# A change to a kernel

A Trainium2 kernel in Tile. Each change is traced through the code before it is run; then its result is given, and at the end why.

## The inputs

From the reference program:

~~~python
kernel_name = 'mk_prb_d1_jaxref_r8_c0c512'
~~~

The reference program's inputs, by name, type and shape:

~~~text
L0_attn_hidden_states: float32 [2, 512, 512]
L0_attn_qkv_w: float32 [12288, 512]
L0_attn_out_w: float32 [512, 4096]
L0_attn_gate_w: float32 [4096, 512]
L0_attn_norm_w: float32 [4096]
L0_ffn_W_base: float32 [512, 512]
L0_ffn_b_base: float32 [512]
L0_ffn_W_router: float32 [8, 512]
L0_ffn_A: float32 [8, 16, 512]
L0_ffn_B: float32 [8, 512, 16]
~~~

## The kernel

This version passes the check below.

~~~python
from collections import defaultdict
from contextlib import ExitStack
import numpy as np
import concourse.bass as bass
import concourse.tile as tile
from concourse import mybir
from concourse._compat import with_exitstack
from concourse.masks import make_identity
F32 = mybir.dt.float32
AF = mybir.ActivationFunctionType
ALU = mybir.AluOpType
AX = mybir.AxisListType
PSUM = bass.MemoryType.PSUM
DRAM = bass.MemoryType.DRAM
P = 128
B, S, HID = 2, 512, 512
H, D = 32, 128
KC = HID // P
TB = S // P
NT = B * TB
HG = 4
NG = H // HG
NP = H // 2
NE, R = 8, 16
ER = NE * R
SCALING = 32 / R
EPS = 1e-5
LOWEST = -3.0e38
SLOPE = (1 / 2 ** (8 / H)) ** (np.arange(H) + 1.0) * (1.0 - 1 / (32 - 1 + 1e-5) + 1e-5)
BLOCK_DECAY = [float(x) for x in np.exp(-SLOPE * P).astype(np.float32)]
@with_exitstack
def attn_moe_kernel(ctx: ExitStack, tc: tile.TileContext, x, qk_w, v_w, gate_w, out_w, norm_w,
                    decay, base_w, base_b, router_a_w, lora_b, out):
    nc = tc.nc
    dram = ctx.enter_context(tc.tile_pool(name="dram", bufs=1, space=DRAM))
    keep = ctx.enter_context(tc.tile_pool(name="keep", bufs=1))
    ps = ctx.enter_context(tc.tile_pool(name="ps", bufs=1, space=PSUM))
    attention = ctx.enter_context(ExitStack())
    work = attention.enter_context(tc.tile_pool(name="work", bufs=1))
    projections = ctx.enter_context(ExitStack())
    def right(name):
        return projections.enter_context(tc.tile_pool(name=name, bufs=1, side="right"))
    seeded = [ps.tile([P, 512], F32, tag=f"sd{i}", name=f"sd{i}") for i in range(3)]
    banks = {"fr": 2, "sc": 2, "at": 1}
    def bank(tag):
        return ps.tile([P, 512], F32, tag=tag, name=f"ps_{tag}", bufs=banks[tag])
    RING = {"qk": (2, 5), "v": (1, 5), "gate": (1, 3), "scores": (1, 3), "gT": (1, 2), "sq": (1, 1)}
    def ring(tag, shape=None):
        n, bufs = RING[tag]
        return work.tile(shape or [P, n * 512], F32, tag=tag, name=tag, bufs=bufs)
    def mm(o, lhsT, rhs, start, stop):
        nc.tensor.matmul(o, lhsT, rhs, start=start, stop=stop)
    ssq = [keep.tile([P, S], F32, tag=f"ssq{b}", name=f"ssq{b}") for b in range(B)]
    ident = keep.tile([P, P], F32, tag="ident", name="ident")
    ones = keep.tile([P, 1], F32, tag="ones", name="ones")
    nw = keep.tile([P, H], F32, tag="nw", name="nw")
    g_kept = [dram.tile([P, 2, 2, B, S // 2], F32, tag=f"g_kept{p}", name=f"g_kept{p}") for p in range(NP)]
    v_kept, gate_kept = ([dram.tile([P, 2, HG, B, S], F32, tag=f"{n}_kept{i}", name=f"{n}_kept{i}")
                          for i in range(NG // 2)] for n in ("v", "gate"))
    x_kept, x_base = (dram.tile([P, NT, HID], F32, tag=n, name=n) for n in ("x_kept", "x_base"))
    routed = dram.tile([P, NT, NE + ER], F32, tag="routed", name="routed")
    eps = keep.tile([P, 1], F32, tag="eps", name="eps")
    def root(sp, mean_sq, n, name):
        y = sp.tile([P, n], F32, tag=f"{name}y", name=f"{name}y")
        z = sp.tile([P, n], F32, tag=f"{name}z", name=f"{name}z")
        nc.scalar.activation(z, mean_sq, AF.Sqrt, bias=eps)
        return mean_sq, y, z
    def inv_sqrt(mean_sq, y, z):
        nc.vector.reciprocal(y, z)
        nc.vector.scalar_tensor_tensor(z, mean_sq, EPS, y, ALU.add, ALU.mult)
        nc.vector.scalar_tensor_tensor(z, z, -0.5, y, ALU.mult, ALU.mult)
        nc.vector.scalar_tensor_tensor(y, z, 1.5, y, ALU.add, ALU.mult)
        return y
    xs = right("xs")
    aw = right("aw")
    VG = 2 * (NG // 2)
    NSET = VG + NG
    blocks, sums2, operand = {}, {}, {}
    def kind(n):
        return 2 if n >= VG else n % 2
    def load_block(n, fo, ko):
        t = blocks[n, fo, ko] = aw.tile([P, 2, 2, 256], F32, tag="raw", name="raw", bufs=5)
        ks = slice(2 * ko, 2 * ko + 2)
        for i in range(2):
            if kind(n) == 0:
                nc.sync.dma_start(t[:, i], v_w[n - n % 2 + i][:, ks, fo * 256 : (fo + 1) * 256])
            elif kind(n) == 1:
                h = 4 * (n - n % 2) + 4 * i + 2 * fo
                nc.sync.dma_start(t[:, i], gate_w[h : h + 2, :, ks, :].rearrange("f p k d -> p f (k d)"))
            else:
                nc.sync.dma_start(t[:, :, i, :],
                                  qk_w[4 * (n - VG) + 2 * fo + i][:, :, ks, :].rearrange("p u k d -> p u (k d)"))
            yield
    def load_blocks(n, *of):
        for fo, ko in of:
            if (n, fo, ko) not in blocks:
                yield from load_block(n, fo, ko)
    def inner(n, block, fi, ki):
        x_, y_ = (ki, fi) if kind(n) == 0 else (fi, ki)
        return block[:, :, x_, y_ * P : (y_ + 1) * P]
    def encode(n, q):
        def outer(k, a, b, op):
            t = sums2[n, k] = aw.tile([P, 2, 2, 256], F32, tag="s", name="s", bufs=3)
            nc.gpsimd.tensor_tensor(t, a, b, op)
        b = {(i, j): blocks.get((n, i, j)) for i in range(2) for j in range(2)}
        if q == 6:
            outer(1, b[1, 0], b[1, 1], ALU.add)
            yield
            outer(2, sums2[n, 1], b[0, 0], ALU.subtract)
            yield
        elif q == 7:
            outer(3, b[0, 0], b[1, 0], ALU.subtract)
        elif q == 3:
            t = sums2[n, 4] = sums2[n, 2]
            nc.gpsimd.tensor_tensor(t, b[0, 1], t, ALU.subtract)
        for _ in range(1 if q == 6 else 3):
            yield
        block = {1: b[0, 0], 2: b[0, 1], 3: sums2.get((n, 4)), 4: b[1, 1], 5: sums2.get((n, 1)),
                 6: sums2.get((n, 2)), 7: sums2.get((n, 3))}[q]
        a11, a12, a21, a22 = (inner(n, block, i, j) for i in range(2) for j in range(2))
        e = aw.tile([P, 4, 2, P], F32, tag="e", name="e", bufs=3)
        nc.gpsimd.tensor_tensor(e[:, 0], a21, a22, ALU.add)
        yield
        nc.gpsimd.tensor_tensor(e[:, 1], e[:, 0], a11, ALU.subtract)
        yield
        nc.gpsimd.tensor_tensor(e[:, 2], a11, a21, ALU.subtract)
        yield
        nc.gpsimd.tensor_tensor(e[:, 3], a12, e[:, 1], ALU.subtract)
        operand[n, q] = {1: a11, 2: a12, 3: e[:, 3], 4: a22, 5: e[:, 0], 6: e[:, 1], 7: e[:, 2]}
    rounds = []
    for n in range(NSET):
        start = {0: [(0, 1), (1, 1), (0, 6)], 1: [(0, 4), (1, 6)]}.get(n, [(n, 1), (n - 1, 4), (n, 6)])
        rounds += start + [(n, q) for q in (2, 5, 7, 3)]
    rounds.append((NSET - 1, 4))
    xnT = xs.tile([P, KC, S], F32, tag="xnT", name="xnT")
    b22 = xs.tile([P, 2, S], F32, tag="b22", name="b22")
    xsum = [xs.tile([P, 2, S], F32, tag=f"xsum{i}", name=f"xsum{i}") for i in range(4)]
    xt = [xs.tile([P, 4, S // 2], F32, tag=f"xt{q}", name=f"xt{q}") for q in range(1, 8)]
    b11, b21 = xnT[:, 0:2], xnT[:, 2:4]
    b12 = ring("qk", [P, 2, S])
    with tc.tile_pool(name="setup", bufs=1, side="right") as sp:
        x_sb = [sp.tile([P, HID], F32, tag=f"x{t}", name=f"x{t}") for t in range(NT)]
        nc.gpsimd.memset(eps, EPS)
        make_identity(nc, ident)
        nc.gpsimd.memset(ones, 1.0)
        wra = sp.tile([P, KC, NE + ER], F32, tag="wra", name="wra")
        wbase = sp.tile([P, KC, HID], F32, tag="wbase", name="wbase")
        for t in range(NT):
            nc.sync.dma_start(x_sb[t], x[t * P : (t + 1) * P, :])
            if t == 3:
                nc.sync.dma_start(wra, router_a_w)
            if t == 5:
                nc.sync.dma_start(wbase, base_w)
        for _ in load_block(0, 0, 0):
            pass
        for _ in load_block(1, 0, 0):
            pass
        nc.sync.dma_start(nw, norm_w)
        def tokens(t, c):
            b, tt = divmod(t, TB)
            of = slice(tt * P, (tt + 1) * P)
            return xnT[:, c, of] if b == 0 else b12[:, c, of] if c < 2 else b22[:, c - 2, of]
        ra_sb = sp.tile([P, NT, NE + ER], F32, tag="ra_sb", name="ra_sb")
        stats = sp.tile([P, NT, 6], F32, tag="stats", name="stats")
        mv = sp.tile([P, NT, 2], F32, tag="mv", name="mv")
        groups = ((0,), (1,), (2,), (3, 4), (5, 6), (7,))
        roots = {}
        def statistics(t):
            nc.vector.bn_stats(stats[:, t, :], x_sb[t])
            nc.vector.bn_aggr(mv[:, t, :], stats[:, t, :])
            for g, ts in enumerate(groups):
                if t == ts[-1]:
                    roots[g] = root(sp, mv[:, ts[0] : t + 1, 1], len(ts), f"ln{g}")
        def transpose(t, xn):
            b, tt = divmod(t, TB)
            of = slice(tt * P, (tt + 1) * P)
            tp = bank("fr")
            for c in range(KC):
                nc.tensor.transpose(tp[:, c * P : (c + 1) * P], xn[:, c * P : (c + 1) * P], ident)
            tp = tp.rearrange("p (c s) -> p c s", c=KC)
            if b == 0:
                nc.scalar.copy(xnT[:, :, of], tp)
            else:
                nc.scalar.copy(b12[:, :, of], tp[:, 0:2])
                nc.scalar.copy(b22[:, :, of], tp[:, 2:4])
        def router(t):
            ra = bank("sc")
            for c in range(KC):
                mm(ra[:, : NE + ER], tokens(t, c), wra[:, c, :], c == 0, c == KC - 1)
            nc.scalar.copy(ra_sb[:, t, :], ra[:, : NE + ER])
        def base():
            for t in range(NT):
                bp = seeded[t % 3]
                for c in range(KC):
                    mm(bp, tokens(t, c), wbase[:, c, :], c == 0, c == KC - 1)
                    if c == KC - 1:
                        o = ring("scores")
                        nc.scalar.copy(o, bp)
                        nc.sync.dma_start(x_base[:, t, :], o)
                    yield
        chunks = base()
        with tc.manual_schedule(engines={getattr(mybir.EngineType, e) for e in ("PE", "Activation", "DVE", "Pool", "SP")}):
            statistics(0)
            statistics(1)
            for g, ts in enumerate(groups):
                rstd = inv_sqrt(*roots[g])
                xns = []
                for i, t in enumerate(ts):
                    xn = ring("gate")
                    (nc.vector if t < NT - 1 else nc.gpsimd).tensor_scalar(
                        xn, x_sb[t], mv[:, t, 0:1], rstd[:, i : i + 1], ALU.subtract, ALU.mult)
                    xns.append(xn)
                for t in range(2 * g, 2 * g + 2) if 0 < g < 4 else ():
                    statistics(t)
                for t, xn in zip(ts, xns):
                    transpose(t, xn)
                    if t:
                        router(t - 1)
                    if t > 1:
                        next(chunks)
            router(NT - 1)
            nc.sync.dma_start(routed, ra_sb)
            for _ in load_blocks(0, (1, 0), (1, 1), (0, 1)):
                pass
            for i in range(2):
                for _ in encode(*rounds[i]):
                    pass
            nc.gpsimd.tensor_scalar(nw, nw, 0.5, None, ALU.mult)
            for _ in chunks:
                pass
            xo = dict(zip(range(1, 8), (b11, b21, b22, xsum[3], xsum[0], xsum[1], xsum[2])))
            HB = S // 2
            for q in (1, 2, 6, 5, 7, 3, 4):
                if q == 6:
                    nc.vector.tensor_tensor(xsum[0], b12, b11, ALU.subtract)
                    nc.vector.tensor_tensor(xsum[1], b22, xsum[0], ALU.subtract)
                    nc.vector.tensor_tensor(xsum[2], b22, b12, ALU.subtract)
                    nc.vector.tensor_tensor(xsum[3], b21, xsum[1], ALU.subtract)
                i11, i12, i21, i22 = (xo[q][:, c, j * HB : (j + 1) * HB] for c in range(2) for j in range(2))
                t = xt[q - 1]
                nc.vector.tensor_tensor(t[:, 0], i12, i11, ALU.subtract)
                nc.vector.tensor_tensor(t[:, 1], i22, t[:, 0], ALU.subtract)
                nc.vector.tensor_tensor(t[:, 2], i22, i12, ALU.subtract)
                nc.vector.tensor_tensor(t[:, 3], i21, t[:, 1], ALU.subtract)
    last_products = ctx.enter_context(ExitStack())
    aw2 = last_products.enter_context(tc.tile_pool(name="aw2", bufs=1, side="right"))
    state_of = {}
    outer_sums = {}
    def temp(tag):
        return aw2.tile([P, 512], F32, tag=tag, name=tag, bufs=1 if tag.endswith("2") else 2)
    def inner_product(o, r, i, first):
        n, q = rounds[r]
        a = operand[n, q][i]
        x_ = {1: xo[q][:, 0, :HB], 2: xo[q][:, 1, :HB], 3: xo[q][:, 1, HB:], 4: xt[q - 1][:, 3],
              5: xt[q - 1][:, 0], 6: xt[q - 1][:, 1], 7: xt[q - 1][:, 2]}[i]
        for u in range(2):
            if kind(n) == 0:
                nc.tensor.matmul(o.rearrange("p (g j d) -> p j g d", g=2, j=2)[:, u], x_[:, u * P : (u + 1) * P],
                                 a, start=first and u == 0, stop=True, skip_group_check=True)
            else:
                nc.tensor.matmul(o[:, u * HB : (u + 1) * HB], a[:, u], x_, start=first and u == 0, stop=True,
                                 skip_group_check=True)
    ADDED = {1: [(None, "x1")], 6: [("x1", "u2")], 5: [("u2", "u4")], 7: [("u2", "u3"), ("u4", (1, 1))],
             2: [("x1", (0, 0))], 3: [("u4", (0, 1))], 4: [("u3", (1, 0))]}
    qk, masks = {}, {}
    def load_mask(head):
        mask = work.tile([P, 2, P], F32, tag="mask", name="mask", bufs=4)
        nc.sync.dma_start(mask[:, 0, :], decay[head][:, :P])
        nc.sync.dma_start(mask[:, 1, :], decay[head][P - 1, P : 2 * P].partition_broadcast(P))
        return mask
    def place(n, fo, to, ij):
        fi, ti = divmod(ij, 2)
        if kind(n) < 2:
            return ring("v")
        item = 4 * (n - VG) + 2 * fo + fi, to
        if item not in qk:
            qk[item] = ring("qk", [P, 2, S])
            masks[item] = load_mask(item[0])
        return qk[item][:, :, ti * HB : (ti + 1) * HB]
    def result(n, fo, to, ij, v):
        fi, ti = divmod(ij, 2)
        if kind(n) == 1:
            nc.scalar.activation(v, v, AF.Tanh, scale=0.5)
        else:
            nc.scalar.activation(v, v, AF.Silu)
        if kind(n) < 2:
            kept = (v_kept, gate_kept)[kind(n)][n // 2]
            nc.sync.dma_start(kept[:, :, 2 * fo + fi, to, ti * HB : (ti + 1) * HB],
                              v.rearrange("p (u y) -> p u y", u=2))
        elif ij in (1, 2):
            complete((4 * (n - VG) + 2 * fo + fi, to))
    def after(r, i):
        n, q = rounds[r]
        st = state_of[r]
        adds = ADDED[q]
        def put(ij, v, more, in_sbuf=False):
            for (_, to), t in zip(adds, more):
                new = isinstance(to, str)
                o = outer_sums[n, to][ij] if new else place(n, *to, ij)
                def halves(t):
                    return t.rearrange("p (u y) -> p u y", u=2) if len(o.shape) == 3 else t
                if t is None:
                    nc.scalar.copy(o, v)
                else:
                    engine = nc.gpsimd if new and in_sbuf else nc.vector
                    engine.tensor_tensor(o, halves(v), halves(t), ALU.add)
                if not new:
                    result(n, *to, ij, o)
        def addends(ij):
            return [outer_sums[n, src][ij] if src else None for src, _ in adds]
        def taken(tag, v, ij):
            got = []
            for j, t in enumerate(addends(ij)):
                o = temp(tag + "2" * j)
                if t is None:
                    nc.scalar.copy(o, v)
                else:
                    nc.vector.tensor_tensor(o, v, t, ALU.add)
                got.append(o)
            return got
        if i == 1:
            st["pb"] = seeded[0]
            nc.scalar.copy(st["pb"], st["pa"])
        elif i == 5:
            if len(adds) == 1:
                st["y"] = taken("y", st["pc"], 3)
            else:
                st["y"] = temp("y")
                nc.scalar.copy(st["y"], st["pc"])
        elif i == 2:
            put(0, st["pa"], addends(0))
        elif i == 6:
            st["pd"] = seeded[1 + r % 2]
            nc.scalar.copy(st["pd"], st["pb"])
            st["w"] = taken("w", st["pb"], 1)
        elif i == 3:
            put(1, st["pc"], st["w"])
        elif i == 7:
            if len(adds) == 1:
                put(3, st["pd"], st["y"])
            else:
                c = temp("w2")
                nc.vector.tensor_tensor(c, st["pd"], st["y"], ALU.add)
                put(3, c, addends(3), in_sbuf=True)
        elif i == 4:
            put(2, st["pd"], addends(2))
    moe = {}
    def route():
        f = work.tile([P, 4, NT, NE], F32, tag="squares", name="squares", bufs=2)
        g = work.tile([P, 8, NT], F32, tag="kd", name="kd", bufs=2)
        lg, prio, hit1, hit2 = (f[:, i] for i in range(4))
        c1, m2, c2, w1, w2 = (g[:, i] for i in range(5))
        hl = moe["hl"] = ring("qk", [P, NT, NE, R])
        nc.sync.dma_start(lg, routed[:, :, :NE])
        nc.sync.dma_start(hl, routed[:, :, NE:].rearrange("p t (e r) -> p t e r", e=NE))
        for e in range(NE):
            nc.gpsimd.memset(prio[:, :, e : e + 1], float(NE - e))
        def wide(v):
            return v.unsqueeze(2).to_broadcast([P, NT, NE])
        def largest(m, c, hit):
            nc.vector.tensor_reduce(m, lg, AX.X, ALU.max)
            nc.vector.tensor_tensor(hit, lg, wide(m), ALU.is_equal)
            nc.vector.tensor_tensor(hit, hit, prio, ALU.mult)
            nc.vector.tensor_reduce(c, hit, AX.X, ALU.max)
            nc.vector.tensor_tensor(hit, hit, wide(c), ALU.is_equal)
        m1 = temp("w")[:, :NT]
        largest(m1, c1, hit1)
        nc.vector.scalar_tensor_tensor(lg, hit1, LOWEST, lg, ALU.mult, ALU.add)
        largest(m2, c2, hit2)
        nc.vector.tensor_tensor(w2, m1, m2, ALU.subtract)
        nc.scalar.activation(w2, w2, AF.Tanh, scale=0.5)
        nc.vector.tensor_scalar(w1, w2, SCALING / 2, SCALING / 2, ALU.mult, ALU.add)
        nc.vector.tensor_scalar(w2, w2, -SCALING / 2, SCALING / 2, ALU.mult, ALU.add)
        nc.vector.tensor_tensor(hit1, hit1, wide(w1), ALU.mult)
        nc.vector.tensor_tensor(hit2, hit2, wide(w2), ALU.mult)
        nc.vector.tensor_tensor(hit1, hit1, hit2, ALU.add)
        hl = hl.rearrange("p t e r -> p (t e) r")
        nc.vector.tensor_tensor(hl, hl, hit1.rearrange("p t e -> p (t e)").unsqueeze(2).to_broadcast([P, NT * NE, R]),
                                ALU.mult)
    def transpose_experts():
        hT = moe["hT"] = ring("qk", [P, NT, P])
        moe["wlb"], moe["bias"] = ring("scores"), ring("scores")
        nc.sync.dma_start(moe["wlb"], lora_b)
        nc.sync.dma_start(moe["bias"], base_b.partition_broadcast(P))
        for q in range(2):
            tp = bank("at")
            for i in range(4):
                nc.tensor.transpose(tp[:, i * P : (i + 1) * P],
                                    moe["hl"][:, q * 4 + i].rearrange("p e r -> p (e r)"), ident)
            nc.scalar.copy(hT[:, 4 * q : 4 * q + 4, :], tp.rearrange("p (t n) -> p t n", t=4))
    def experts(t):
        o, x_ = ring("gate"), ring("gate")
        nc.sync.dma_start(o, x_base[:, t, :])
        nc.sync.dma_start(x_, x[t * P : (t + 1) * P, :])
        nc.gpsimd.tensor_tensor(o, o, moe["bias"], ALU.add)
        nc.gpsimd.tensor_tensor(o, o, x_, ALU.add)
        lp = bank("at")
        mm(lp, moe["hT"][:, t, :], moe["wlb"], True, True)
        nc.vector.tensor_tensor(o, o, lp, ALU.add)
        nc.sync.dma_start(x_kept[:, t, :], o)
    later = defaultdict(list)
    ready = {}
    items = []
    now = [0]
    seen = set()
    def complete(item):
        items.append(item)
        g = running[len(items) - 1] = attend(*item)
        ready[len(items) - 1] = now[0] + 4
        for slots in (1, 2, 3, 6):
            later[now[0] + slots].append(g)
    def attend(head, b):
        s_, u, f = head // 8, head // HG % 2, head % HG
        q, k = qk[head, b][:, 0], qk.pop((head, b))[:, 1]
        mask = masks.pop((head, b))
        v = ring("v")
        nc.sync.dma_start(v, v_kept[s_][:, u, f, b, :])
        yield
        squares = work.tile([P, 4, TB - 1, 32], F32, tag="squares", name="squares", bufs=2)
        nc.vector.transpose(squares.rearrange("p c j d -> p j c d"), k[:, : (TB - 1) * P])
        yield
        kept = dram.tile([P, 4, TB - 1, 32], F32, tag="k_kept", name="k_kept", bufs=3)
        nc.sync.dma_start(kept, squares)
        yield
        kt = work.tile([P, 4, TB - 1, 32], F32, tag="kt", name="kt", bufs=2)
        for c in range(4):
            nc.sync.dma_start(kt[32 * c : 32 * c + 32], kept[:, c].rearrange("(a i) j d -> i a j d", a=4))
        yield
        pc = bank("sc")
        for j in range(TB):
            mm(pc[:, j * P : (j + 1) * P], k[:, j * P : (j + 1) * P], q[:, j * P : (j + 1) * P], True, True)
        sc = ring("scores", [P, TB, P])
        nc.vector.tensor_tensor(sc, pc.rearrange("p (j n) -> p j n", j=TB),
                                mask[:, 0, :].unsqueeze(1).to_broadcast([P, TB, P]), ALU.mult)
        qd = work.tile([P, TB - 1, P], F32, tag="qd", name="qd", bufs=3)
        nc.gpsimd.tensor_tensor(qd, q[:, P:].rearrange("p (j n) -> p j n", j=TB - 1),
                                mask[:, 1, :].unsqueeze(1).to_broadcast([P, TB - 1, P]), ALU.mult)
        gate = ring("gate")
        nc.sync.dma_start(gate, gate_kept[s_][:, u, f, b, :])
        yield
        kd = work.tile([P, TB - 1, P], F32, tag="kd", name="kd", bufs=2)
        nc.scalar.activation(kd.rearrange("p j (a d) -> p a j d", a=4), kt, AF.Copy,
                             scale=mask[:, 0, P - 1 : P])
        yield
        pu = bank("sc")
        for j in range(TB - 1):
            mm(pu[:, j * P : (j + 1) * P], kd[:, j, :], v[:, j * P : (j + 1) * P], True, True)
        state = work.tile([P, TB - 1, D], F32, tag="state", name="state", bufs=2)
        nc.vector.tensor_copy(state[:, 0, :], pu[:, :P])
        for j in range(1, TB - 1):
            nc.vector.scalar_tensor_tensor(state[:, j, :], state[:, j - 1, :], BLOCK_DECAY[head],
                                           pu[:, j * P : (j + 1) * P], ALU.mult, ALU.add)
        yield
        pa = bank("at")
        for j in range(TB):
            o = pa[:, j * P : (j + 1) * P]
            mm(o, v[:, j * P : (j + 1) * P], sc[:, j, :], True, j == 0)
            if j:
                mm(o, state[:, j - 1, :], qd[:, j - 1, :], False, True)
        gT = ring("gT")
        nc.vector.scalar_tensor_tensor(gT, gate, 1.0, pa, ALU.add, ALU.mult)
        if b not in seen:
            seen.add(b)
            nc.scalar.activation(ssq[b], pa, AF.Square)
        else:
            sq = ring("sq")
            nc.scalar.activation(sq, pa, AF.Square)
            nc.gpsimd.tensor_tensor(ssq[b], ssq[b], sq, ALU.add)
        yield
        nc.sync.dma_start(g_kept[head // 2][:, :, head % 2, b, :], gT.rearrange("p (f s) -> p f s", f=2))
        yield
    running = {}
    ITEMS = H * B
    def stages():
        for i in range(ITEMS + 2):
            if i < ITEMS:
                while i not in ready or ready[i] > now[0]:
                    yield None
            if 1 <= i <= ITEMS:
                next(running[i - 1])
            if i < ITEMS:
                yield False
                next(running[i])
                yield True
            if 1 <= i <= ITEMS:
                yield False
                next(running[i - 1])
                yield True
            if i >= 2:
                yield False
                next(running[i - 2])
                later[now[0] + 2].append(running[i - 2])
                yield True
    stage = stages()
    HT, HO = S // 2, HID // 2
    w_o, gated, gsum, wsum = {}, {}, {}, {}
    FIRST, LAST = (1, 6, 5, 7), (2, 3, 4)
    def load_out_w(p, w):
        g, h = divmod(2 * p, HG)
        nc.sync.dma_start(w, out_w[g][:, h : h + 2, :])
        w_o[p] = w
    def scale_out_w(p):
        for j in range(2):
            w = w_o[p][:, j, :]
            nc.scalar.activation(w, w, AF.Copy, scale=nw[:, 2 * p + j : 2 * p + j + 1])
    def load_gated(f, p, a=None):
        if a is None:
            a = gated_pool.tile([P, 2, B, HT], F32, tag="gated", name="gated", bufs=4)
        nc.sync.dma_start(a, g_kept[p][:, f])
        gated[f, p] = a
    def operand_parts(f, p, s, t, engine=nc.vector):
        gsum[f, p], wsum[f, p] = s, t
        a, w = gated[f, p], w_o[p]
        b11, b12, b21, b22 = w[:, 0, :HO], w[:, 0, HO:], w[:, 1, :HO], w[:, 1, HO:]
        for i, (l, r, op, l2, r2) in enumerate((
                (a[:, 0, 1], a[:, 1, 1], ALU.add, b12, b11), (s[:, 0], a[:, 0, 0], ALU.subtract, b22, t[:, 0]),
                (a[:, 0, 0], a[:, 0, 1], ALU.subtract, b22, b12), (a[:, 1, 0], s[:, 1], ALU.subtract, b21, t[:, 1]))):
            engine.tensor_tensor(s[:, i], l, r, op)
            nc.gpsimd.tensor_tensor(t[:, i], l2, r2, ALU.subtract)
            yield
    def operands(f, p, where, bufs=3):
        return operand_parts(f, p, where.tile([P, 4, HT], F32, tag="gsum", name="gsum", bufs=bufs),
                             where.tile([P, 4, HO], F32, tag="wsum", name="wsum", bufs=bufs))
    def out_product(f, p, n, sums, only=None):
        a, w = gated[f, p], w_o[p]
        if n in (1, 2):
            l, r = a[:, n - 1, 0], w[:, n - 1, :HO]
        else:
            s, t = gsum[f, p], wsum[f, p]
            l, r = {3: (s[:, 3], w[:, 1, HO:]), 4: (a[:, 1, 1], t[:, 3]), 5: (s[:, 0], t[:, 0]),
                    6: (s[:, 1], t[:, 1]), 7: (s[:, 2], t[:, 2])}[n]
        for i in range(2):
            if only in (None, i):
                nc.tensor.matmul(sums[n][:, i * HO : (i + 1) * HO], l[:, i * P : (i + 1) * P], r,
                                 start=p == 0 and i == 0, stop=p == NP - 1, skip_group_check=True)
    EARLY = 4
    sums = [{}, {}]
    early = iter([(0, 1), (1, 1), (0, 5), (0, 6), (2, 1), (0, 7)] + [(i, n) for i in (1, 2) for n in (5, 6, 7)] +
                 [(3, n) for n in (1, 5, 6, 7)])
    ENDS = {-28: ("w", 0, "raw"), -25: ("g", 0, "raw"), -22: ("w", 1, "raw"), -18: ("g", 1, "raw"),
            -16: ("scale", 0), -10: ("sums", 0), -9: ("scale", 1), -8: ("sums", 0), -7: ("w", 2, "s"),
            -6: ("sums", 0), -4: ("sums", 0), -3: ("g", 2, "e"), -1: ("scale", 2), 3: ("sums", 1), 4: ("sums", 1),
            5: ("sums", 1), 6: ("sums", 1)}
    RINGS = {"raw": 5, "s": 3, "e": 3}
    parts = {}
    def end_buffer(tag, shape):
        return aw.tile([P] + shape, F32, tag=tag, name=tag, bufs=RINGS[tag])
    def begin_output(k):
        what, p, *tag = ENDS.get(k, (None, None))
        if what == "w":
            load_out_w(p, end_buffer(*tag, [2, HID]))
        elif what == "g":
            load_gated(0, p, end_buffer(*tag, [2, B, HT]))
        elif what == "scale":
            scale_out_w(p)
        elif what == "sums":
            if p not in parts:
                parts[p] = operand_parts(0, p, end_buffer("s", [4, HT]), end_buffer("e", [4, HO]),
                                         nc.vector if p else nc.gpsimd)
            next(parts[p])
    def early_product():
        e = next(early, None)
        if e:
            out_product(0, *e, sums[0])
    SLOTS = ((0, 1), (0, 5), (1, 7), (0, 2), (0, 6), (0, 3), (1, 4))
    credit = 0.0
    in_order = ctx.enter_context(ExitStack())
    for k in range(7 * len(rounds) + 7):
        now[0] = k
        r0, m = divmod(k, 7)
        if m == 0:
            if r0 < len(rounds) and rounds[r0] == (VG, 1):
                in_order.enter_context(tc.manual_schedule(engines={getattr(mybir.EngineType, e) for e in (
                    "PE", "Activation", "DVE", "Pool", "SP")}))
            if r0 == 2:
                route()
            if r0 == 5:
                transpose_experts()
            if r0 in range(8, 8 + 3 * NT, 3):
                experts((r0 - 8) // 3)
            if r0 + 2 < len(rounds):
                coming = encode(*rounds[r0 + 2])
            if r0 < len(rounds):
                n, q = rounds[r0]
                state_of[r0] = {}
                for _, to in ADDED[q]:
                    if to == "u3":
                        outer_sums[n, to] = outer_sums[n, "u2"]
                    elif isinstance(to, str):
                        if (n, q) == (1, 1):
                            t = [ring("qk", [P, 2, 512]) for _ in range(2)]
                            outer_sums[n, to] = [t[ij // 2][:, ij % 2] for ij in range(4)]
                        else:
                            t = aw2.tile([P, 4, 512], F32, tag="sum", name="sum", bufs=3)
                            outer_sums[n, to] = [t[:, ij] for ij in range(4)]
                weights = load_blocks(n + 1, *{5: ((0, 0),), 7: ((1, 0), (1, 1)), 3: ((0, 1),)}.get(q, ())
                                      if n + 1 < NSET else ())
        if m % 2 == 0:
            next(weights, None)
        for g in later.pop(k, ()):
            next(g)
        begin_output(k - 7 * len(rounds))
        if r0 == len(rounds) and SLOTS[m][0] == 0:
            if m == 0:
                sums[0].update({1: bank("fr"), 6: bank("fr"), 5: seeded[0], 7: seeded[1]})
            early_product()
        begun = None
        if items:
            credit = min(credit + 24 / 49, 1.5)
            if credit >= 1:
                begun = next(stage)
        back, i = SLOTS[m]
        r = r0 - back
        if 0 <= r < len(rounds):
            st = state_of[r]
            if i in (1, 5):
                st["pa" if i == 1 else "pc"] = bank("fr" if kind(rounds[r][0]) == 2 or i == 1 else "sc")
            inner_product(st[{1: "pa", 2: "pa", 5: "pc", 3: "pc", 6: "pb", 7: "pd", 4: "pd"}[i]], r, i, i in (1, 5))
            after(r, i)
        if r0 + 2 < len(rounds):
            next(coming, None)
        if begun is False:
            next(stage)
            credit -= 1
    last_products.close()
    early_pool = last_products.enter_context(tc.tile_pool(name="early", bufs=1, side="right"))
    more = (_ for p in range(2, EARLY) for _ in operands(0, p, early_pool, 2))
    def early_buffer(p, shape):
        return early_pool.tile([P] + shape, F32, tag=f"{shape[0]}x{shape[1]}of{p}", name="early")
    def pass_on():
        for k in sorted(later):
            for g in later.pop(k):
                next(g)
    last = later.pop(max(later))
    pass_on()
    now[0] += 4
    for left, _ in enumerate(begun for begun in stage if begun):
        if left == 0:
            load_out_w(3, early_buffer(3, [2, HID]))
            load_gated(0, 3, early_buffer(3, [2 * B, HT]).rearrange("p (h b) t -> p h b t", h=2))
        elif left == 3:
            for g in last:
                next(g)
            load_gated(0, 4, end_buffer("raw", [2, B, HT]))
        if left == 5:
            scale_out_w(3)
        elif left in (6, 7):
            load_out_w(left - 2, early_buffer(left - 1, [2, HID]))
        for _ in range({4: 0, 5: 0, 6: 2, 7: 2}.get(left, 1)):
            next(more, None)
        early_product()
        if left:
            pass_on()
    pass_on()
    for _ in more:
        pass
    for _ in range(4 * EARLY):
        early_product()
    in_order.close()
    attention.close()
    gated_pool = ctx.enter_context(tc.tile_pool(name="gated_pool", bufs=1))
    pr = bank("at")
    sums[0][2], sums[0][3], sums[0][4] = bank("sc"), bank("sc"), seeded[2]
    def next_out_w(p, where):
        load_out_w(p, where.tile([P, 2, HID], F32, tag=f"wo{p}", name="wo"))
        scale_out_w(p)
    for p in (4, 5):
        scale_out_w(p)
    for i in range(EARLY):
        for n in LAST:
            out_product(0, i, n, sums[0])
        if i == 2:
            for b in range(B):
                for tt in range(TB):
                    mm(pr[:, b * TB + tt : b * TB + tt + 1], ssq[b][:, tt * P : (tt + 1) * P], ones, True, True)
            mean_sq = gated_pool.tile([P, B * TB], F32, tag="mean_sq", name="mean_sq")
            nc.vector.tensor_scalar(mean_sq, pr[:, : B * TB], 1.0 / (H * D), None, ALU.mult)
            rms = inv_sqrt(*root(gated_pool, mean_sq, B * TB, "rms"))
    todo = [(0, p) for p in range(EARLY, NP)] + [(1, p) for p in range(NP)]
    HELD = 3
    def finish(f, n, b, half, u, v):
        y = late.tile([P, 2, HO], F32, tag=f"y{n}", name=f"y{n}")
        for i in range(2):
            t = b * TB + 2 * f + i
            nc.vector.scalar_tensor_tensor(y[:, i], u[:, i * HO : (i + 1) * HO], rms[:, t : t + 1],
                                           x_back[:, t, half * HO : (half + 1) * HO], ALU.mult, ALU.add)
        for i in range(2):
            t = b * TB + 2 * f + i
            nc.vector.scalar_tensor_tensor(y[:, i], v[:, i * HO : (i + 1) * HO], rms[:, t : t + 1],
                                           y[:, i], ALU.mult, ALU.add)
            nc.sync.dma_start(out[t * P : (t + 1) * P, half * HO : (half + 1) * HO], y[:, i])
    def whole(n):
        return late.tile([P, 2 * HO], F32, tag=n, name=n)
    def first_results(f):
        m = sums[f]
        p1, p5, u2, u3, u4 = (whole(n) for n in ("p1", "p5", "u2", "u3", "u4"))
        nc.scalar.copy(p1, m[1])
        nc.vector.tensor_tensor(u2, m[6], p1, ALU.add)
        nc.scalar.copy(p5, m[5])
        nc.vector.tensor_tensor(u3, m[7], u2, ALU.add)
        nc.vector.tensor_tensor(u4, u2, p5, ALU.add)
        return p1, p5, u3, u4
    for i, (f, p) in enumerate(todo):
        if (f, p) == (0, 6):
            last_products.close()
            projections.close()
            late = right("late")
            x_back = late.tile([P, NT, HID], F32, tag="x_back", name="x_back")
            nc.sync.dma_start(x_back, x_kept)
        if i + 1 < len(todo):
            load_gated(*todo[i + 1])
        coming = NP * f + p + 2
        if coming < NP + EARLY:
            next_out_w(coming % NP, gated_pool if coming < 8 else late)
        if (f, p) == (1, 0):
            sums[1][1] = bank("at")
            sums[1][6], sums[1][5], sums[1][7], sums[1][4] = bank("fr"), bank("fr"), seeded[0], seeded[1]
            sums[1][2], sums[1][3] = bank("sc"), bank("sc")
        for _ in operands(f, p, gated_pool):
            pass
        for n in FIRST + (LAST if f == 0 or p < NP - HELD else ()):
            out_product(f, p, n, sums[f])
        if (f, p) == (0, NP - 1):
            p1, p5, u3, u4 = first_results(0)
            finish(0, 1, 0, 0, p1, sums[0][2])
            finish(0, 2, 0, 1, u4, sums[0][3])
            finish(0, 3, 1, 0, u3, sums[0][4])
            finish(0, 4, 1, 1, u3, p5)
    for n in LAST:
        for i in range(2):
            for p in range(NP - HELD, NP):
                out_product(1, p, n, sums[1], i)
        if n == 2:
            p1, p5, u3, u4 = first_results(1)
            finish(1, 4, 1, 1, u3, p5)
            finish(1, 1, 0, 0, p1, sums[1][2])
        else:
            finish(1, n, *((0, 1, u4) if n == 3 else (1, 0, u3)), sums[1][n])
def _decay():
    base = 1.0 / 2.0 ** (8.0 / H)
    slope = base ** (np.arange(H) + 1.0) * (1.0 - 1 / (32 - 1 + 1e-5) + 1e-5)
    dist = np.arange(S)[None, :] - np.arange(P)[:, None]
    table = np.where(dist >= 0, np.exp(-slope[:, None, None] * np.maximum(dist, 0)), 0.0)
    return table.astype(np.float32)
def _chunked(w):
    return w.reshape(w.shape[0], KC, P).transpose(2, 1, 0)
def kernel(**inputs):
    import concourse.bacc as bacc
    from concourse.bass_utils import run_bass_kernel_spmd
    a = {n.removeprefix("L0_"): np.asarray(v) for n, v in inputs.items()}
    qkv = a["attn_qkv_w"].reshape(H, 3, D, KC, P)
    router_a = np.concatenate([a["ffn_W_router"], a["ffn_A"].reshape(ER, HID)], axis=0)
    laid = {
        "x": a["attn_hidden_states"].reshape(B * S, HID),
        "qk_w": qkv[:, :2].transpose(0, 4, 1, 3, 2),
        "v_w": qkv[:, 2].reshape(NG, HG, D, KC, P).transpose(0, 4, 3, 1, 2).reshape(NG, P, KC, HG * D),
        "gate_w": a["attn_gate_w"].reshape(H, D, KC, P).transpose(0, 3, 2, 1),
        "out_w": a["attn_out_w"].reshape(HID, NG, HG, D).transpose(1, 3, 2, 0),
        "norm_w": a["attn_norm_w"].reshape(H, D).transpose(1, 0),
        "decay": _decay(),
        "base_w": _chunked(a["ffn_W_base"]),
        "base_b": a["ffn_b_base"],
        "router_a_w": _chunked(router_a),
        "lora_b": a["ffn_B"].transpose(0, 2, 1).reshape(ER, HID),
    }
    nc = bacc.Bacc("TRN2", target_bir_lowering=False, num_devices=1)
    arrays, args = {}, []
    for name, v in laid.items():
        v = np.ascontiguousarray(v)
        arrays[f"in_{name}"] = v
        args.append(nc.dram_tensor(f"in_{name}", v.shape, mybir.dt.from_np(v.dtype), kind="ExternalInput").ap())
    args.append(nc.dram_tensor("out_0", (B * S, HID), F32, kind="ExternalOutput").ap())
    with tile.TileContext(nc) as tc:
        attn_moe_kernel(tc, *args)
    r = run_bass_kernel_spmd(nc, [arrays], core_ids=[0])
    return r.results[0]["out_0"].reshape(B, S, HID)
~~~

## The check

Each version is built for the chip and then run in the instruction-level simulator with its race detector on. The run must end, and the outputs must be finite and agree with the reference within bounds. A version can fail by a data race, a semaphore race, a deadlock, NaN or inf, wrong values, a read of memory that it has not written, or a refusal by the build. The simulator fills memory that was never written with NaN and refuses most reads of bytes that still belong to an earlier tile. Tile gives a tile its slot at its first write; tiles of one tag take their slots in the order in which the code first writes them, while other ready work may be reordered; a deadlock over slots is found when the kernel is built.

## Change 1, to the kernel above

~~~diff
--- before.py
+++ after.py
@@ -52,7 +52,6 @@
         nc.tensor.matmul(o, lhsT, rhs, start=start, stop=stop)
     ssq = [keep.tile([P, S], F32, tag=f"ssq{b}", name=f"ssq{b}") for b in range(B)]
     ident = keep.tile([P, P], F32, tag="ident", name="ident")
-    ones = keep.tile([P, 1], F32, tag="ones", name="ones")
     nw = keep.tile([P, H], F32, tag="nw", name="nw")
     g_kept = [dram.tile([P, 2, 2, B, S // 2], F32, tag=f"g_kept{p}", name=f"g_kept{p}") for p in range(NP)]
     v_kept, gate_kept = ([dram.tile([P, 2, HG, B, S], F32, tag=f"{n}_kept{i}", name=f"{n}_kept{i}")
@@ -141,8 +140,8 @@
     with tc.tile_pool(name="setup", bufs=1, side="right") as sp:
         x_sb = [sp.tile([P, HID], F32, tag=f"x{t}", name=f"x{t}") for t in range(NT)]
         nc.gpsimd.memset(eps, EPS)
+        nc.scalar.activation(sp.tile([P, 1], F32, tag="first", name="first"), eps, AF.Sqrt)
         make_identity(nc, ident)
-        nc.gpsimd.memset(ones, 1.0)
         wra = sp.tile([P, KC, NE + ER], F32, tag="wra", name="wra")
         wbase = sp.tile([P, KC, HID], F32, tag="wbase", name="wbase")
         for t in range(NT):
@@ -360,20 +359,25 @@
         def largest(m, c, hit):
             nc.vector.tensor_reduce(m, lg, AX.X, ALU.max)
             nc.vector.tensor_tensor(hit, lg, wide(m), ALU.is_equal)
+            yield
             nc.vector.tensor_tensor(hit, hit, prio, ALU.mult)
             nc.vector.tensor_reduce(c, hit, AX.X, ALU.max)
             nc.vector.tensor_tensor(hit, hit, wide(c), ALU.is_equal)
         m1 = temp("w")[:, :NT]
-        largest(m1, c1, hit1)
+        yield from largest(m1, c1, hit1)
+        yield
         nc.vector.scalar_tensor_tensor(lg, hit1, LOWEST, lg, ALU.mult, ALU.add)
-        largest(m2, c2, hit2)
+        yield from largest(m2, c2, hit2)
+        yield
         nc.vector.tensor_tensor(w2, m1, m2, ALU.subtract)
         nc.scalar.activation(w2, w2, AF.Tanh, scale=0.5)
+        yield
         nc.vector.tensor_scalar(w1, w2, SCALING / 2, SCALING / 2, ALU.mult, ALU.add)
         nc.vector.tensor_scalar(w2, w2, -SCALING / 2, SCALING / 2, ALU.mult, ALU.add)
         nc.vector.tensor_tensor(hit1, hit1, wide(w1), ALU.mult)
         nc.vector.tensor_tensor(hit2, hit2, wide(w2), ALU.mult)
         nc.vector.tensor_tensor(hit1, hit1, hit2, ALU.add)
+        yield
         hl = hl.rearrange("p t e r -> p (t e) r")
         nc.vector.tensor_tensor(hl, hl, hit1.rearrange("p t e -> p (t e)").unsqueeze(2).to_broadcast([P, NT * NE, R]),
                                 ALU.mult)
@@ -382,12 +386,13 @@
         moe["wlb"], moe["bias"] = ring("scores"), ring("scores")
         nc.sync.dma_start(moe["wlb"], lora_b)
         nc.sync.dma_start(moe["bias"], base_b.partition_broadcast(P))
-        for q in range(2):
-            tp = bank("at")
-            for i in range(4):
-                nc.tensor.transpose(tp[:, i * P : (i + 1) * P],
-                                    moe["hl"][:, q * 4 + i].rearrange("p e r -> p (e r)"), ident)
-            nc.scalar.copy(hT[:, 4 * q : 4 * q + 4, :], tp.rearrange("p (t n) -> p t n", t=4))
+        squares, moved = ring("qk", [P, 4, NT, 32]), ring("qk", [P, 4, NT, 32])
+        nc.vector.transpose(squares.rearrange("p c t i -> p t c i"), moe["hl"].rearrange("p t e r -> p (t e r)"))
+        kept = dram.tile([P, 4, NT, 32], F32, tag="h_kept", name="h_kept")
+        nc.sync.dma_start(kept, squares)
+        for c in range(4):
+            nc.sync.dma_start(moved[32 * c : 32 * c + 32], kept[:, c].rearrange("(a i) t n -> i a t n", a=4))
+        nc.scalar.copy(hT.rearrange("p t (a n) -> p a t n", a=4), moved)
     def experts(t):
         o, x_ = ring("gate"), ring("gate")
         nc.sync.dma_start(o, x_base[:, t, :])
@@ -459,6 +464,7 @@
                 mm(o, state[:, j - 1, :], qd[:, j - 1, :], False, True)
         gT = ring("gT")
         nc.vector.scalar_tensor_tensor(gT, gate, 1.0, pa, ALU.add, ALU.mult)
+        yield
         if b not in seen:
             seen.add(b)
             nc.scalar.activation(ssq[b], pa, AF.Square)
@@ -476,7 +482,7 @@
             if i < ITEMS:
                 while i not in ready or ready[i] > now[0]:
                     yield None
-            if 1 <= i <= ITEMS:
+            if 1 <= i < ITEMS:
                 next(running[i - 1])
             if i < ITEMS:
                 yield False
@@ -485,11 +491,14 @@
             if 1 <= i <= ITEMS:
                 yield False
                 next(running[i - 1])
+                if i == ITEMS - 1:
+                    next(running[i])
                 yield True
             if i >= 2:
                 yield False
                 next(running[i - 2])
-                later[now[0] + 2].append(running[i - 2])
+                for slots in (1, 2):
+                    later[now[0] + slots].append(running[i - 2])
                 yield True
     stage = stages()
     HT, HO = S // 2, HID // 2
@@ -535,8 +544,8 @@
                                  start=p == 0 and i == 0, stop=p == NP - 1, skip_group_check=True)
     EARLY = 4
     sums = [{}, {}]
-    early = iter([(0, 1), (1, 1), (0, 5), (0, 6), (2, 1), (0, 7)] + [(i, n) for i in (1, 2) for n in (5, 6, 7)] +
-                 [(3, n) for n in (1, 5, 6, 7)])
+    early = iter([(0, 1), (1, 1), (0, 5), (0, 6), (0, 7), (2, 1)] + [(i, n) for i in (1, 2) for n in (5, 6, 7)] +
+                 [(1, 4)] + [(3, n) for n in (1, 5, 6, 7)])
     ENDS = {-28: ("w", 0, "raw"), -25: ("g", 0, "raw"), -22: ("w", 1, "raw"), -18: ("g", 1, "raw"),
             -16: ("scale", 0), -10: ("sums", 0), -9: ("scale", 1), -8: ("sums", 0), -7: ("w", 2, "s"),
             -6: ("sums", 0), -4: ("sums", 0), -3: ("g", 2, "e"), -1: ("scale", 2), 3: ("sums", 1), 4: ("sums", 1),
@@ -573,7 +582,7 @@
                 in_order.enter_context(tc.manual_schedule(engines={getattr(mybir.EngineType, e) for e in (
                     "PE", "Activation", "DVE", "Pool", "SP")}))
             if r0 == 2:
-                route()
+                routing = route()
             if r0 == 5:
                 transpose_experts()
             if r0 in range(8, 8 + 3 * NT, 3):
@@ -595,6 +604,8 @@
                             outer_sums[n, to] = [t[:, ij] for ij in range(4)]
                 weights = load_blocks(n + 1, *{5: ((0, 0),), 7: ((1, 0), (1, 1)), 3: ((0, 1),)}.get(q, ())
                                       if n + 1 < NSET else ())
+        if r0 > 1:
+            next(routing, None)
         if m % 2 == 0:
             next(weights, None)
         for g in later.pop(k, ()):
@@ -624,7 +635,7 @@
             credit -= 1
     last_products.close()
     early_pool = last_products.enter_context(tc.tile_pool(name="early", bufs=1, side="right"))
-    more = (_ for p in range(2, EARLY) for _ in operands(0, p, early_pool, 2))
+    third, fourth = (operands(0, p, early_pool, 2) for p in range(2, EARLY))
     def early_buffer(p, shape):
         return early_pool.tile([P] + shape, F32, tag=f"{shape[0]}x{shape[1]}of{p}", name="early")
     def pass_on():
@@ -636,46 +647,60 @@
     now[0] += 4
     for left, _ in enumerate(begun for begun in stage if begun):
         if left == 0:
+            sums[0][4] = seeded[2]
             load_out_w(3, early_buffer(3, [2, HID]))
             load_gated(0, 3, early_buffer(3, [2 * B, HT]).rearrange("p (h b) t -> p h b t", h=2))
         elif left == 3:
             for g in last:
                 next(g)
             load_gated(0, 4, end_buffer("raw", [2, B, HT]))
-        if left == 5:
+        if left == 6:
             scale_out_w(3)
-        elif left in (6, 7):
+        if left in (6, 7):
             load_out_w(left - 2, early_buffer(left - 1, [2, HID]))
-        for _ in range({4: 0, 5: 0, 6: 2, 7: 2}.get(left, 1)):
-            next(more, None)
+        if left < 3:
+            next(third)
         early_product()
+        if left == 0:
+            out_product(0, 0, 4, sums[0])
+        if left in (7, 8):
+            next(fourth)
         if left:
             pass_on()
     pass_on()
-    for _ in more:
-        pass
     for _ in range(4 * EARLY):
+        next(fourth, None)
         early_product()
+    for pair in (third, fourth):
+        for _ in pair:
+            pass
     in_order.close()
     attention.close()
     gated_pool = ctx.enter_context(tc.tile_pool(name="gated_pool", bufs=1))
-    pr = bank("at")
-    sums[0][2], sums[0][3], sums[0][4] = bank("sc"), bank("sc"), seeded[2]
+    sums[0][2], sums[0][3] = bank("sc"), bank("sc")
     def next_out_w(p, where):
         load_out_w(p, where.tile([P, 2, HID], F32, tag=f"wo{p}", name="wo"))
         scale_out_w(p)
+    turned = gated_pool.tile([P, B * S // 32, 32], F32, tag="turned", name="turned")
+    part = gated_pool.tile([P, 4, B, TB], F32, tag="part", name="part")
+    parts_of = gated_pool.tile([P, 4, B * TB], F32, tag="parts_of", name="parts_of")
+    total = gated_pool.tile([P, B * TB], F32, tag="total", name="total")
+    part_kept = dram.tile([P, 4, B, TB], F32, tag="part_kept", name="part_kept")
+    for b in range(B):
+        nc.vector.transpose(turned[:, b * S // 32 : (b + 1) * S // 32].rearrange("p n c -> p (n c)"), ssq[b])
+    nc.vector.tensor_reduce(part.rearrange("p q b t -> p b t q"),
+                            turned.rearrange("p (b t q) c -> p b t q c", b=B, t=TB), AX.X, ALU.add)
+    nc.sync.dma_start(part_kept, part)
+    for q in range(4):
+        nc.sync.dma_start(parts_of[32 * q : 32 * q + 32], part_kept[:, q].rearrange("(a i) b t -> i a (b t)", a=4))
+    nc.vector.tensor_reduce(total, parts_of.rearrange("p a n -> p n a"), AX.X, ALU.add)
+    nc.vector.tensor_scalar(total, total, 1.0 / (H * D), None, ALU.mult)
+    rms = inv_sqrt(*root(gated_pool, total, B * TB, "rms"))
     for p in (4, 5):
         scale_out_w(p)
     for i in range(EARLY):
-        for n in LAST:
+        for n in LAST if i > 1 else (2, 3):
             out_product(0, i, n, sums[0])
-        if i == 2:
-            for b in range(B):
-                for tt in range(TB):
-                    mm(pr[:, b * TB + tt : b * TB + tt + 1], ssq[b][:, tt * P : (tt + 1) * P], ones, True, True)
-            mean_sq = gated_pool.tile([P, B * TB], F32, tag="mean_sq", name="mean_sq")
-            nc.vector.tensor_scalar(mean_sq, pr[:, : B * TB], 1.0 / (H * D), None, ALU.mult)
-            rms = inv_sqrt(*root(gated_pool, mean_sq, B * TB, "rms"))
     todo = [(0, p) for p in range(EARLY, NP)] + [(1, p) for p in range(NP)]
     HELD = 3
     def finish(f, n, b, half, u, v):
~~~

### Trace

1. Hunks in order.
 - `ones` leaves `keep`. A scratch tile `first` in `sp` receives a Sqrt of `eps`.
 - `route` becomes a generator, advanced by `next(routing, None)` once per slot from `r0 == 2`.
 - `transpose_experts` drops PE and bank `at`. It uses a DVE 32x32 transpose, DRAM tile `h_kept` and two more `qk` tiles.
 - `attend` gains a yield between `gT` and Square. `stages` moves the last item's `kd` earlier, and each item gets two `later` entries.
 - The `early` list is reordered and gains `(1, 4)`. `more` splits into `third` and `fourth`. `sums[0][4] = seeded[2]` is set at `left == 0`.
 - The RMS sum moves from PE/`pr` to DVE plus DRAM (`turned`, `part`, `part_kept`, `parts_of`, `total`). The `n = 4` products for p = 0, 1 leave the later loop.

2. `first` and `ones`. The only reader of `ones` was the removed `mm(pr...)`. `eps` is memset on the line before the Sqrt that reads it, and Tile orders the two. One padded [P,1] tile leaves the left side and one joins the right, so space is even.

3. Does `route` finish in time? Its yields are one inside each `largest`, one after each, one after Tanh and one after the `hit1` sum: six yields, so seven segments. `r0 = 2` gives `next` at m = 0..6, and the seventh performs the `hl` multiply. `transpose_experts` runs at `r0 == 5`, after it. `m1 = temp("w")` is taken at m = 0 and last read by `w2 = m1 - m2` in segment five (m = 4), before that slot's `taken("w", ...)`. Tag `w` has 2 bufs; round 1's tile is last read at m = 5 of `r0 = 1`. No cycle.

4. Is `qk` (5 bufs) overfilled? First writes run: `b12`; x1 `t[0]` (r0 = 1, i = 2); `hl` (r0 = 2, m = 0); x1 `t[1]` (r0 = 2, m = 2, i = 7); `squares`; `moved`; `hT`. `b12` is last read in the `xsum` setup. The x1 pair lives until rounds 8 and 9, `(1, 6)` and `(1, 2)`. At `moved`, five slots hold t0, t1, hl, squares and moved. `hT` is called first but written last, by the `nc.scalar.copy`. By then `hl` was last read by the DVE transpose, and `squares` by the DMA to `kept`. Neither release depends on `hT`, so a slot is available. Each shape is 1024 fp32, the ring's size.

5. Indices of the new transpose. `squares[32a+i, c, t, j] = hl[32a+j, t, 32c+i]`. Then `moved[32c+i, a, t, n] = kept[32a+i, c, t, n] = hl[32a+n, t, 32c+i]`. The copy gives `hT[er, t, 32a+n]`, which is expert row by token, as `mm(lp, moe["hT"][:, t, :], ...)` needs. DMA shapes match: [32,4,8,32] on both sides, with partitions in dim 0. These have the form of `attend`'s own `squares`/`kept`/`kt` lines. PE's `ident` is still written for the other transposes.

6. Do `attend` advances still match? There are now ten yields. Each item gets four `later` entries from `complete`, then A (pc), kd, B (pu), C (pa, gT), then two more: ten. For item 63 the guard `1 <= i < ITEMS` skips kd at i = 64, and `if i == ITEMS - 1: next(running[i])` supplies it at i = 63. For middle item 30, kd comes at i = 31, pu in that iteration, pa at i = 32. The count stays ten.

7. Does `last = later.pop(max(later))` still pick item 63's fourth step? The final `complete` occurs at the last slot K (i = 4, back 1), giving K+1, K+2, K+3, K+6. C entries reach at most K+2, so max is K+6. Its position at `left == 3` can swap which call performs kt or pc, yet a generator's own order cannot change, and six advances precede B64.

8. Bank `at` has one buf, and Square now reads `pa` one slot later. In the main loop `later.pop(k)` runs before any stage step, and consecutive C steps lie three True steps apart. At the end C64 and C65 are adjacent, but `pass_on()` at the bottom of each `left` body after the first emits Square and the store first. Square on ACT and the `gT` read on DVE share the bank; the Trainium skill's PSUM page calls reads against reads a collision too, and Tile serializes this same-bank pair. `gT` (2 bufs) is stored at k+2, as before.

9. `early`. At `r0 = 112` five products run: (0,1),(1,1),(0,5),(0,6),(0,7). (0,7) opens `seeded[1]`; the last round r = 111 uses `seeded[1 + 1] = seeded[2]`, and r = 110's read of `seeded[1]` was traced at r0 = 111, m = 6. `sums` part 0 finished at -4. `seeded[2]` is read by `put(2)` at m = 6 of r0 = 112, before `out_product(0, 0, 4)` at left 0, whose first half carries `start`. The second half lacks it and overwrites cleared bits. Later p values accumulate.

10. Operands of early products. `third` emits parts 0..2 at left 0..2; (2,5),(2,6),(2,7) come at index 9..11, i.e. left 4..6. (1,4) at left 7 needs part 3 of `sums` 1, emitted at 6. `scale_out_w(3)` at left 6 precedes `fourth` at 7. With nine trips (3,1) is at left 8, then each closing trip emits a part before (3,5),(3,6),(3,7). With eight trips the parts also lead. Remaining parts are drained before products 3 and 4 of p = 2, 3. `(2, 3)` for i = 0, 1 omits n = 4 exactly once each.

11. RMS. `turned[32a+i, n, c] = ssq[32a+c, 32n+i]` with n = 4t+q in each batch. The reduce gives `part[32a+i, q, b, t]`; the DMAs give `parts_of[32q+i, a, 4b+t]`; the second reduce sums a. `total[p, 4b+t]` has the old `pr` layout, and the scale `1/(H*D)` is kept. Is the reduce legal? Input is [P,2,4,4,32], four free dims; the SBUF page of the Trainium skill gives a 4-D tensor layout for an operand's step/count pairs, and these dims are contiguous. Output [P,2,4,4] matches. Data are fp32 in SBUF. Every byte of `turned`, `part` and `parts_of` is written before reading.

12. Space after `attention.close()`: `gated_pool` gains about 4.4 KB, to about 53.6 KB; `keep` is about 4.8 KB; `xs` + `aw` + early are 135 KB. The sum is about 194 KB of 208 KiB (213 KB).

13. No fault was found. The riskiest spots are the third `qk` tile, closed by `hl`'s last read in `nc.vector.transpose(squares...)`, and the five-dim `tensor_reduce`, closed by its contiguous dims. Forecast: it should pass.

Verdict before the run: it passes the check (chance of passing: 83 in 100).

### Result

The version read memory that it had not written, or went out of bounds.

~~~text
RuntimeError: Attempt to read data for sbuf tensor gsum_8118 (id: 1497) accessed memory that's potentially conflicting with
  - sum_7619 (line 603, id: 1400)
~~~

## Trying a fix

The message reports a read of `gsum_8118` on bytes that still belong to `sum_7619`, id 1400, line 603: a closed `aw2` tile beneath `early_pool`. Item 61 is ready at k = 786, but the credits, recounted from item 59's start at 779, put its first step at 791, after the last slot, 790. The closing loop therefore makes 12 trips (3 + 3 + 3 + 2 + 1), not step 10's nine. `(3, 7)` is early entry 16, so it runs at `left` 11 and reads `s[:, 2]`. The change advances `fourth` only at 7 and 8, which writes parts 0 and 1; part 2 comes after the loop. The old `more` advanced on every later trip. Part 2 must precede trip 11; a third advance at 9 supplies it. `third` needs no such mend: parts 0 to 2 precede trips 4 to 6.

~~~diff
--- before.py
+++ after.py
@@ -664,5 +664,5 @@
         if left == 0:
             out_product(0, 0, 4, sums[0])
-        if left in (7, 8):
+        if left in (7, 8, 9):
             next(fourth)
         if left:
~~~

Parts 0, 1 and 2 of `fourth` are now written at trips 7, 8 and 9, ahead of `(3, 5)`, `(3, 6)` and `(3, 7)` at 9, 10 and 11. Part 3 still comes after the loop, before the products 3 and 4. No tile or byte is added, and the inputs are loaded and scaled by trip 6. The remaining risk is a later fault in the new RMS path that this read hid; its indices were recounted and agree. Chance of passing: 87 in 100.

The patched version passed the check.

The run confirms that the third advance of `fourth` removes the refused read; no later fault shows, and the patched version was not run on a chip. The patch cures the fault and gives up no part of the change. "The old `more` advanced on every later trip" is false: its eight parts were finished by `left` 7. The new RMS hunk was run only together with the others.

## Why change 1 failed

The rule is the check's own: most reads are refused while their bytes still belong to an earlier tile, and Tile cannot order a read after a write that the code issues later.

On a chip (not run) the matmul, issued before part 2's writes, would use stale data and corrupt `sums[0][7]`.

The trace in hindsight. Step 10 went wrong. It took "With nine trips (3,1) is at left 8, then each closing trip emits a part before (3,5),(3,6),(3,7)" and also tried eight trips, without counting. Eight to eleven trips would have been safe; twelve is not.

The printed code gave the count: `credit = min(credit + 24 / 49, 1.5)`, the `ready` times set in `complete`, the seven-slot rounds and the yields of `stages`. Eight items per 49 slots need 24 steps, exactly the credit rate.

Step 13's "No fault was found" falls with step 10. Step 7's "can swap which call performs kt or pc" lacked the same count: with twelve trips item 63's `pc` advance comes at `left` 6, after the `kt` advance at `left == 3`, so nothing is swapped; this was harmless. Step 12's total is an estimate and played no part in the result.

To carry over. When a change splits or thins a generator that feeds a consumer inside a drain loop whose length another generator sets, count the loop's trips from its rate and readiness rules, then list for each trip which part is written and which is read.
